# A change to a kernel

A Trainium2 kernel in raw Bass. Each change is traced through the code before it is run; then its result is given, and at the end why.

## The inputs

From the reference program:

~~~python
kernel_name = 'mk_adaln_ffn_d2_seqx_r4_2b4a86'
~~~

The reference program's inputs, by name, type and shape:

~~~text
x: float32 [2, 1024, 256]
fside_16xSxS_0: float32 [16, 1024, 1024]
cond_64: float32 [2, 64]
mask_BxS_bk0: bool [2, 1024]
L0_cond_g_in: float32 [256]
L0_cond_null_attn_bias: float32 [16]
L0_cond_Wq: float32 [256, 1024]
L0_cond_Wkv: float32 [256, 128]
L0_cond_Wo: float32 [1024, 256]
L0_cond_g_out: float32 [256]
L0_ffn_norm_weight: float32 [256]
L0_ffn_router_weight: float32 [16, 256]
L0_ffn_router_bias: float32 [16]
L0_ffn_fc1_weight: float32 [16, 1024, 256]
L0_ffn_fc1_bias: float32 [16, 1024]
L0_ffn_fc2_weight: float32 [16, 256, 1024]
L0_ffn_fc2_bias: float32 [16, 256]
L1_cond_wt: float32 [8, 256]
L1_cond_wg: float32 [8, 64]
L1_cond_w_gate: float32 [8, 256, 128]
L1_cond_w_up: float32 [8, 256, 128]
L1_cond_w_down: float32 [8, 128, 256]
L1_cond_sw_gate: float32 [256, 256]
L1_cond_sw_up: float32 [256, 256]
L1_cond_sw_down: float32 [256, 256]
L1_ffn_w_router: float32 [256, 8]
L1_ffn_w1: float32 [8, 256, 1024]
L1_ffn_b1: float32 [8, 1024]
L1_ffn_w2: float32 [8, 1024, 256]
L1_ffn_b2: float32 [8, 256]
~~~

## The kernel

This version passes the check below. Parts that the changes do not touch are left out, as marked.

~~~python
from contextlib import ExitStack
import concourse.bass as bass
from concourse import mybir
P = 128
F32 = mybir.dt.float32
I32 = mybir.dt.int32
U32 = mybir.dt.uint32
U8 = mybir.dt.uint8
BF16 = mybir.dt.bfloat16
F32R = mybir.dt.float32r
HIGH = -4096
ALU = mybir.AluOpType
# ... lines 13 to 29 left out
NSUB = 3
WIDE = SUB * NSUB
# ... lines 32 to 34 left out
WCOLS = NSUB * (HALVES * HBLK + 3)
HCOLS = NSUB * (HBLK + 3)
# ... lines 37 to 51 left out
def moe_kernel(nc, x, bias, cond, condT, mask, g_in, null_bias, wq, wkv, wo, g_out, norm_w, rw, rb,
               w1, b1, w2, b2, wt, wg, wgate, wup, wdown, wdownT, wr, v1, c1, v2, c2, out, upto="end"):
    with ExitStack() as ctx:
        def sem(name):
            return ctx.enter_context(nc.semaphore(name))
# ... lines 57 to 82 left out
        w_in = [sem(f"w_in{u}") for u in range(RING)]
        consts_done = sem("consts_done")
        x_in = sem("x_in")
# ... lines 86 to 108 left out
        wq_in, wo_in = sem("wq_in"), sem("wo_in")
# ... lines 110 to 135 left out
        att_in, mask_in, moments, rooted, zeroed, acc0_zero, mask_step, pool_step = [
            sem(n) for n in ("att_in", "mask_in", "moments", "rooted", "zeroed", "acc0_zero", "mask_step", "pool_step")]
# ... lines 138 to 203 left out
        with ExitStack() as ph:
# ... lines 205 to 208 left out
            nv2_ready, nv2_turned, nv2_kept, unseen_done, unseen_kept, wn_parts, wn_done = [
                sem(n) for n in ("nv2_ready", "nv2_turned", "nv2_kept", "unseen_done", "unseen_kept", "wn_parts", "wn_done")]
            stats_done, xn_row, xn_t, xn_col, xn_kept, kv_done, kv_kept = [
                sem(n) for n in ("stats_done", "xn_row", "xn_t", "xn_col", "xn_kept", "kv_done", "kv_kept")]
# ... lines 213 to 233 left out
            (q_proj, q_ready, null_done, q_step, bias_in, staged, comb_ready, bias_ready, s_done, sc_ready, k_step, p_ready,
             alpha_ready, t_done, pt_ready, pv_done, k_done, o_ready, ot_done, ot_ready, o_proj, q_done, f_step, f_root,
             row_turned, col_ready, lg_done, lg_row, lt_done, lt_kept, row_out, ot_high, dead_kept, dead_rows, q_staged, dead_copy) = [sem("t_" + n) for n in (
# ... lines 237 to 251 left out
            def keys_values_sp(sp):
                for s in (stats_done, xn_t, xn_kept, kv_kept):
                    sp.sem_inc(s, 1)
# ... lines 255 to 337 left out
            with nc.Block() as block:
                @block.sync
                def _(sp):
                    for s in (bias_in, pv_done, bias_ready, row_out, k_step, k_done, q_done, dead_kept, null_done):
                        sp.sem_inc(s, 1)
                    keys_values_sp(sp)
                    sp.sem_inc(ot_done, 2)
                    sp.sem_inc(o_ready, 2)
                    for s in (ot_ready, ot_high):
                        sp.sem_inc(s, 1)
                    sp.sem_inc(sc_ready, 5)
# ... lines 349 to 669 left out
        with ExitStack() as picked:
# ... lines 671 to 673 left out
            gathered0 = sem("m_gathered")
            def expert_phase(tag, src, width, dst, out_width, gidx, sidx, gates, from_row, b1t, b2t, w1t, w2t,
# ... lines 676 to 682 left out
                names = ("turned", "xt_ready", "fc1_done", "gelu_done", "fc2_done", "y_read", "yg_ready",
                         "scattered", "gi_set", "si_set", "spare_set", "warm")
                (turned, xt_ready, fc1_done, gelu_done, fc2_done, y_read, yg_ready, scattered, gi_set,
                 si_set, spare_set, warm) = [sem(f"{tag}_{n}") for n in names]
# ... lines 687 to 707 left out
                def sp_part(sp):
                    for s in (fc2_done, y_read, yg_ready):
                        sp.sem_inc(s, 1)
                    with sp.Fori(0, experts // RING - 1) as r:
                        for u in range(RING):
                            if counts is None:
                                sp.wait_ge(fc2_done, done(RING * r + u + 1))
                            else:
                                end = sp.value_load(counts[1][0:1, ds(RING * r + u, 1)], min_val=0, max_val=BLK)
                                sp.wait_ge(fc2_done, done(end))
                            load_expert_at(sp, w1t, w2t, RING * r + u + RING, u)
                def pool_part(pool):
                    def gather(j, n):
                        pool.tensor_copy(gi[:], gidx[:, ds(j, 1)] if not isinstance(j, int) else gidx[:, j:j + 1]).then_inc(gi_set, 1)
                        pool.wait_ge(gi_set, j)
                        held_here(pool, 0)
                        pool.indirect_dma_start(G[:, 0:width], None, src, bass.IndirectOffsetOnAxis(ap=gi[:], axis=0)).then_inc(gathered, 16)
# ... lines 725 to 729 left out
                    gather(1, 1)
                    def body(j, e, u):
# ... lines 732 to 735 left out
                        gather(j + 2, 2)
# ... lines 737 to 739 left out
                        pool.wait_ge(yg_ready, done(j + 1))
# ... lines 741 to 745 left out
                def pe_part(pe):
# ... lines 747 to 756 left out
                    def body(j, e, u):
                        pe.wait_ge(xt_ready, j + 1)
                        for c in range(FC):
# ... lines 760 to 762 left out
                            if c % 4 == 3:
                                ins.then_inc(fc1_done, 1)
                        turn(j + 1)
                        pe.wait_ge(y_read, done(j))
                        for c in range(FC):
                            pe.wait_ge(gelu_done, j * FC + c + 1)
                            ins = pe.matmul(pY[:, 0:D], hT[:, c], w2_sb[:, u, c], start=(c == 0), stop=(c == FC - 1))
                        ins.then_inc(fc2_done, 1)
                    per_block(pe, "pe", body, begin)
                def act_part(act):
                    def body(j, e, u):
                        act.wait_ge(fc2_done, done(j))
                        for c in range(FC):
                            if c % 4 == 0:
                                act.wait_ge(fc1_done, j * 2 + c // 4 + 1)
                            act.activation(hT[:, c], pH[:, c // 4, (c % 4) * P:(c % 4 + 1) * P], act_fn,
                                           bias=b1t[:, ds(e, 1), c]).then_inc(gelu_done, 1)
# ... lines 780 to 782 left out
                def dve_part(dve):
# ... lines 784 to 793 left out
                    def body(j, e, u):
                        dve.wait_ge(fc1_done, j * 2 + 2)
                        column(j + 1)
                        dve.wait_ge(fc2_done, done(j + 1))
                        dve.wait_ge(yg_ready, done(j))
# ... lines 799 to 804 left out
                        dve.tensor_scalar(yg[:, 0:D], yt[:], gate, None, ALU.mult).then_inc(yg_ready, 1)
                    per_block(dve, "dve", body)
                return sp_part, pool_part, pe_part, act_part, dve_part
            with ExitStack() as ph:
# ... lines 809 to 844 left out
                soft, soft_exp, gates_out, step, e_in, chunk_in, lists_in, pe_step, c_step, pr_kept, idx_set, mine_kept = [
                    sem(n) for n in ("soft", "soft_exp", "gates_out", "pick_step", "e_in", "chunk_in", "lists_in",
# ... lines 847 to 1033 left out
        before = sb("before", [P, P], into=late)
# ... lines 1035 to 1060 left out
        G = sb("nG", [SUB, NSUB, YROW], into=late)
        gk = sb("gk", [SUB, 4 * NSUB, E1], into=late)
        xh = sb("nxh", [P, KD, WIDE], F32R, into=late)
        xl = sb("nxl", [P, KD, WIDE], F32R, into=late)
        gi3 = sb("gi3", [SUB, NSUB], U32, into=late)
        si3 = sb("si3", [SUB, 2, NSUB], U32, into=late)
# ... lines 1067 to 1074 left out
        late_const, c_late, result_set, y_out = sem("late_const"), sem("c_late"), sem("result_set"), sem("y_out")
        w_hi, w_lo = sem("w_hi"), sem("w_lo")
        W_ROUND = E0 // RING
        (r_step, r_dve, r_act, r_pe, r_hot, r_tokens, tables) = [sem(f"r_{n}") for n in (
# ... lines 1079 to 1082 left out
        (gathered, turned, xh_ready, x_ready, gk_ready, scattered, gi_set, si_set) = [sem(f"n_{n}") for n in (
# ... lines 1084 to 1087 left out
        class Slots:
# ... lines 1089 to 1140 left out
                link(dve.tensor_scalar(mine, mine, ROUND, ROUND, ALU.add, ALU.subtract))
                dve.tensor_scalar(mine, mine, 1.0, None, ALU.max).then_inc(r_dve, 1)
            def pe_places(self, pe):
                pe.wait_ge(r_dve, 5 * self.hf + BLOCKS)
                pe.matmul(self.pN, blocks[:, self.hf, 0:1], ident[0:E1, 0:E1], start=True, stop=True)
                pe.matmul(self.pP, before[:], M[:].rearrange("p t e -> p (t e)"), start=True, stop=False)
                pe.matmul(self.pP, counts[:], sooner[:].rearrange("q t e -> q (t e)"), start=False, stop=False)
                if self.hf:
                    pe.matmul(self.pP, blocks[:, 0], every[:].rearrange("q t e -> q (t e)"), start=False, stop=False)
                ahead = upper if self.hf else lower
                pe.matmul(self.pP, blocks[:, self.hf], ahead[:].rearrange("q t e -> q (t e)"), start=False, stop=True).then_inc(r_pe, 1)
            def dve_places(self, dve, link):
                dve.wait_ge(r_pe, 4 * self.hf + PLACED)
                for n in range(2):
                    ins = dve.tensor_tensor(hoh[:, n].rearrange("p t e -> p (t e)"), self.pP,
                                            hoh[:, n].rearrange("p t e -> p (t e)"), ALU.mult)
                link(ins)
                dve.tensor_copy(nblk[:, self.hf], self.pN).then_inc(r_dve, 1)
                link(dve.tensor_reduce(at[:], hoh[:], AX, ALU.add))
                link(dve.tensor_scalar(block_of[:], at[:], 1.0 / SUB, 0.5 / SUB - 0.5, ALU.mult, ALU.add))
                link(dve.tensor_scalar(block_of[:], block_of[:], ROUND, ROUND, ALU.add, ALU.subtract))
                link(dve.scalar_tensor_tensor(lanes[:], block_of[:], -float(SUB), at[:], ALU.mult, ALU.add))
            def dve_hot(self, dve, n):
                dve.tensor_tensor(self.hot[:, n], repeat(column[:, 0:self.cols], HT), bcast(block_of[:, n], self.cols),
                                  ALU.is_equal).then_inc(r_hot, 1)
                dve.tensor_tensor(self.A[:, n], repeat(lane[:], HT), bcast(lanes[:, n], SUB), ALU.is_equal).then_inc(r_hot, 1)
            def pool_tokens(self, pool, n):
                pool.wait_ge(r_hot, 4 * self.hf + 2 * n + 1)
                ts = slice(self.hf * HT, (self.hf + 1) * HT)
                pool.tensor_tensor(self.tok[:, n], self.hot[:, n], bcast(token[:, ts], self.cols), ALU.mult).then_inc(r_tokens, 1)
            def dve_tokens(self, dve, n):
                dve.wait_ge(r_hot, 4 * self.hf + 2 * n + 1)
                ts = slice(self.hf * HT, (self.hf + 1) * HT)
                dve.tensor_tensor(self.tok[:, n], self.hot[:, n], bcast(token[:, ts], self.cols), ALU.mult).then_inc(r_tokens, 1)
            def pe_find(self, pe):
                pe.wait_ge(r_hot, 4 * self.hf + 4)
                pe.wait_ge(r_tokens, 2 * self.hf + 2)
                for n in range(2):
                    for t in range(HT):
                        ins = pe.matmul(self.pM, self.A[:, n, t], self.tok[:, n, t], start=(n == 0 and t == 0),
                                        stop=(n == 1 and t == HT - 1))
                ins.then_inc(r_pe, 1)
            def dve_tables(self, dve, link):
                cols = slice(0, self.cols)
                dve.wait_ge(r_pe, 4 * self.hf + FOUND)
                if self.hf:
                    link(dve.tensor_tensor(found[:], found[:], self.pM, ALU.add))
                else:
                    link(dve.tensor_copy(found[:, cols], self.pM))
                link(dve.tensor_scalar(tok1[:, cols], found[:, cols], 1.0, 0.0, ALU.subtract, ALU.max))
                link(dve.tensor_scalar(empty[:, cols], found[:, cols], 0.0, None, ALU.is_equal))
# ... lines 1192 to 1203 stand in the diff
            for k in range(KD):
                for n in range(NSUB):
                    ins = pe.transpose(pX[:, k, n * SUB:(n + 1) * SUB], G[:, n, k * P:(k + 1) * P], ident[0:SUB, 0:SUB])
            ins.then_inc(turned, 1)
        def columns_high(act, pX, j):
            act.wait_ge(turned, j + 1)
            act.activation(xh[:], pX[:, :, 0:WIDE], ACT.Copy).then_inc(xh_ready, 1)
            slot = ds((j % 4) * NSUB, NSUB) if not isinstance(j, int) else slice((j % 4) * NSUB, (j % 4 + 1) * NSUB)
            act.activation(gk[:, slot], G[:, :, D:YROW], ACT.Copy).then_inc(gk_ready, 1)
        def columns_low(dve, pX, j):
            dve.wait_ge(xh_ready, j + 1)
            dve.tensor_tensor(xl[:], pX[:, :, 0:WIDE], xh[:], ALU.subtract).then_inc(x_ready, 1)
        def weights_of(r):
            return r if r < E1 else 2 * E1 - 2 - r
        SPLITS = 2 * E1 - 1
        with ExitStack() as dense:
            NCH, CH = 4, 512
            TC = CH // P
            GU = 2 * KD * M1
            STEPS = [(e, c) for e in range(2) for c in range(NCH)]
            STEPS += [(e, 2 * hf + c) for hf in range(HALVES) for e in range(2, EG) for c in range(2)]
            FIRST_HALF = 2 * NCH + 2 * E1
            GROUPS = [0, 1] + HALVES * list(range(2, EG))
            first_of = [0, NCH] + [2 * NCH + 2 * n for n in range(HALVES * E1)]
            group_at = [s // NCH if s < 2 * NCH else 2 + (s - 2 * NCH) // 2 for s in range(len(STEPS))]
            LAST = len(STEPS) - 1
            dparts = sb("dparts", [P, EG, 2, YROW], F32R, into=dense)
            gparts = sb("gparts", [P, 2, 2, GU], F32R, into=dense)
            gw = sb("gw", [P, 2, GU], into=dense)
            sums_at = next_at()
            sums = sb("sums", [P, T, D + 1], into=dense)
            hidh = sb("hidh", [P, 2, CH], F32R, into=dense)
            lg = sb("lg2", [P, T, E1], into=dense)
            oh = sb("oh", [P, 2, T, E1], into=dense)
            best2 = sb("best2", [P, 2, T], into=dense)
            red = sb("red", [P, 2, T], into=dense)
            scr = sb("scr", [P, T, E1], into=dense)
            den = sb("den", [P, 2, T], into=dense)
            wt_sb = sb("wt_sb", [P, KD, E1], into=dense)
            wr_sb = sb("wr_sb", [P, KD, E1], into=dense)
            wg_sb = sb("wg_sb", [DH, 2 * E1], into=dense)
            cT = sb("cT", [DH, B], into=dense)
            cond_bias = sb("cond_bias", [2 * E1, B], into=dense)
            router = sb("router", [P, KD, 2 * E1], F32R, into=dense)
            spent = sums[:].rearrange("p t d -> p (t d)")
            half = TC * (D + 1)
            hid = spent[:, 0:2 * CH].rearrange("p (u n) -> p u n", u=2)
            lT = spent[0:2 * E1, 2 * half:2 * half + 2 * CH].rearrange("p (u n) -> p u n", u=2)
            ga, lk = [spent[:, half + n * CH:half + (n + 1) * CH] for n in range(2)]
            hidl = over("hidl", [P, 2, CH], F32R, sums_at + 4 * (T * (D + 1) - 2 * CH))
            wdT = scratch2[:, 0:EG * KD * M1].rearrange("p (e k m) -> p e k m", e=EG, k=KD)
# ... lines 1255 to 1265 left out
            sums_in = [sem(f"f_sums_in{c}") for c in range(NCH)]
            gw_in = [sem(f"gw_in{u}") for u in range(2)]
            (f_in, wd_in, draw_in, f_step, f_pe, f_act, f_exp, row_ready, x_turned, x_high,
             x_low, router_low, lg_done, lt_ready, back) = [sem(f"f_{n}") for n in (
# ... lines 1270 to 1274 left out
            (g_kept, g_split, d_kept, d_split, up_done, ga_ready, lk_ready, hid_ready, hi_ready, lo_ready, down_done,
             acc_done) = [sem(f"d_{n}") for n in (
# ... lines 1277 to 1284 left out
            with nc.Block() as block:
# ... lines 1286 to 1308 left out
                def _(pool):
# ... lines 1310 to 1327 left out
                    rest_up(0)
                    pool.iota(lane[:], pattern=[[1, SUB]], base=0, channel_multiplier=0,
                              allow_small_or_imprecise_dtypes=True).then_inc(late_const, 1)
                    pool.iota(column[:], pattern=[[1, WCOLS]], base=-NSUB, channel_multiplier=0,
                              allow_small_or_imprecise_dtypes=True).then_inc(late_const, 1)
                    pool.iota(token[:], pattern=[[P, T]], base=1, channel_multiplier=1,
                              allow_small_or_imprecise_dtypes=True).then_inc(late_const, 1)
                    pool.iota(spare[:], pattern=[[0, WCOLS // NSUB], [SUB, NSUB]], base=B * N, channel_multiplier=1,
                              allow_small_or_imprecise_dtypes=True).then_inc(late_const, 1)
                    pool.affine_select(out=before[:], in_=ones[:], compare_op=ALU.is_ge, fill=0.0, base=-1,
                                       pattern=[[1, P]], channel_multiplier=-1).then_inc(late_const, 1)
                    def diagonal(to, base, wait, width):
                        pool.wait_ge(late_const, wait)
                        pool.affine_select(out=to, in_=to, compare_op=ALU.not_equal, fill=1.0, base=base,
                                           pattern=[[-1, width]], channel_multiplier=1).then_inc(late_const, 1)
                    def step_consts(s):
                        n = 16 + 2 * s
                        if s < HT - 1:
                            diagonal(sooner[:].rearrange("q t e -> q (t e)"), (s + 1) * E1, n, TE)
                            diagonal(totals[:], -s * E1, n + 1, E1)
                        else:
                            diagonal(totals[:], -s * E1, n, E1)
                            pool.affine_select(out=lower[:], in_=lower[:], compare_op=ALU.is_ge, fill=0.0, base=-1,
                                               pattern=[[0, HT], [1, E1]], channel_multiplier=-1).then_inc(late_const, 1)
                            pool.affine_select(out=upper[:], in_=upper[:], compare_op=ALU.is_ge, fill=0.0, base=-1,
                                               pattern=[[0, HT], [-1, E1]], channel_multiplier=1).then_inc(late_const, 1)
                    rest_down(0)
                    for s in range(LAST + 1):
                        e, c = STEPS[s]
                        pool.wait_ge(hi_ready, s + 1)
                        if s >= 2:
                            pool.wait_ge(down_done, 4 * s - 4)
                        pool.tensor_tensor(hidl[:, s % 2], hid[:, s % 2], hidh[:, s % 2], ALU.subtract).then_inc(lo_ready, 1)
                        if s == 1:
                            rest_up(1)
                        for g in range(2, len(GROUPS)):
                            if first_of[g] - 3 == s:
                                rest_up(g)
                        if s == 2 or 6 <= s < FIRST_HALF - 2 and s % 2 == 0:
                            rest_down(1 if s == 2 else GROUPS[group_at[s + 2]])
                        if 3 <= s < 3 + HT:
                            step_consts(s - 3)
                        if s == FIRST_HALF + 8:
                            slots.pool_tokens(pool, 0)
                        if s == FIRST_HALF + 9:
                            slots.pool_tokens(pool, 1)
                        part = s - FIRST_HALF
                        if 0 <= part < 8:
                            pool.wait_ge(w_hi, part // 2 + 1)
                            k, at8 = part % 4 // 2, slice((part % 2) * 512, (part % 2 + 1) * 512)
                            high, low, raw = ((w1h[0], w1l[0], raw1[0]), (w2h[0], w2l[0], raw2[0]))[part // 4]
# ... lines 1379 to 1388 stand in the diff
                @block.tensor
                def _(pe):
                    def rows_are(c):
                        pe.wait_ge(row_ready, TC * c + TC)
                    def turn_x(c):
                        for k in range(KD):
                            for i in range(TC):
                                ins = pe.transpose(places[c][:, k, i * P:(i + 1) * P], x_sb[:, TC * c + i, k * P:(k + 1) * P], ident[:])
                        ins.then_inc(x_turned, 1)
                    def logits(c):
                        if c >= 2:
                            pe.wait_ge(lt_ready, c - 1)
                        cs = slice(CH * c, CH * c + CH)
                        for n in range(2):
                            for k in range(KD):
                                ins = pe.matmul(pl[0:2 * E1, c % 2], router[:, k], xparts[:, n, k, cs],
                                                start=(n == 0 and k == 0), stop=(n == 1 and k == KD - 1))
                        ins.then_inc(lg_done, 1)
                    def logits_back(c):
                        pe.wait_ge(lt_ready, c + 1)
                        for i in range(TC):
                            t = TC * c + i
                            ins = pe.transpose(pb[:, t * 2 * E1:(t + 1) * 2 * E1], lT[:, c % 2, i * P:(i + 1) * P],
                                               ident[0:2 * E1, 0:2 * E1])
                        ins.then_inc(back, 1)
                    def up(s):
                        g, c = group_at[s], STEPS[s][1]
                        chunk = slice(c * CH, (c + 1) * CH)
                        if s == first_of[g]:
                            pe.wait_ge(g_split, g + 1)
                        if s >= 2:
                            pe.wait_ge(hid_ready, s - 1)
                        for n, pp in ((1, pU[:, s % 2]), (0, pG[:])):
                            if n == 0 and s >= 1:
                                pe.wait_ge(ga_ready, s)
                            for k in range(KD):
                                cs = slice((n * KD + k) * M1, (n * KD + k + 1) * M1)
                                for wn, xn in ((0, 1), (1, 0), (0, 0)):
                                    ins = pe.matmul(pp, gparts[:, g % 2, wn, cs], xparts[:, xn, k, chunk],
                                                    start=(k == 0 and (wn, xn) == (0, 1)), stop=(k == KD - 1 and (wn, xn) == (0, 0)))
                        ins.then_inc(up_done, 1)
                    def down(s):
                        e = STEPS[s][0]
                        pe.wait_ge(lo_ready, s + 1)
                        for j in range(4):
                            if s >= 1:
                                pe.wait_ge(acc_done, 4 * (s - 1) + j + 1)
                            for hn, wn in ((hidl, 0), (hidh, 1), (hidh, 0)):
                                ins = pe.matmul(pY[:, j, 0:YROW], hn[:, s % 2, j * P:(j + 1) * P], dparts[:, e, wn],
                                                start=(hn is hidl), stop=(hn is hidh and wn == 0))
                            ins.then_inc(down_done, 1)
# ... lines 1440 to 1463 left out
                    for s in range(LAST + 1):
                        if s < 2:
                            pe.wait_ge(x_low, s + 3)
                        if s + 2 <= LAST:
# ... lines 1468 to 1489 left out
                    pe.wait_ge(hid_ready, LAST + 1)
# ... lines 1491 to 1494 left out
                def _(act):
# ... lines 1496 to 1520 left out
                    for s in range(LAST + 1):
# ... lines 1522 to 1566 left out
                def _(dve):
# ... lines 1568 to 1639 left out
                    dve.wait_ge(back, NCH)
                    link(dve.tensor_copy(lg[:], both[:, :, 0]))
                    link(dve.tensor_tensor(lg[:], lg[:], both[:, :, 1], ALU.add))
                    link(dve.tensor_reduce(red[:, 0], lg[:], AX, ALU.max))
                    link(dve.tensor_tensor(lg[:], lg[:], bcast(red[:, 0], E1), ALU.subtract))
                    dve.wait_ge(late_const, 4)
                    for s in range(LAST + 1):
                        e, c = STEPS[s]
                        if s + 2 <= LAST:
                            hidden(s + 2)
                        for j in range(4):
                            t = TC * c + j
                            dve.wait_ge(down_done, 4 * s + j + 1)
                            dve.scalar_tensor_tensor(xc[:, t], pY[:, j, 0:YROW], W[:, t, e:e + 1], xc[:, t],
                                                     ALU.mult, ALU.add).then_inc(acc_done, 1)
                        if s < 7:
                            gates(s)
                        part = s - FIRST_HALF
                        if part == -1:
                            dve.wait_ge(acc_done, 4 * FIRST_HALF)
                            slots.dve_first(dve, slot_link)
                        if part == 0:
                            slots.dve_second(dve, slot_link)
                        if part == 3:
                            slots.dve_probs(dve, slot_link)
                        if part == 4:
                            slots.dve_blocks(dve, slot_link)
                        if part == 6:
                            slots.dve_places(dve, slot_link)
                        if part in (7, 8):
                            slots.dve_hot(dve, part - 7)
                        if part == 11:
                            slots.dve_tables(dve, slot_link)
                    columns_low(dve, pU[:], 0)
        if upto == "y":
            return
        with ExitStack() as ph:
            w2h.append(sb("w2h1", [P, KD, F0], F32R, into=ph)[:])
            w2l.append(sb("w2l1", [P, KD, F0], F32R, into=ph)[:])
            h_at = next_at()
            h = sb("nh", [P, FC, WIDE], into=ph)
            hh = sb("nhh", [P, FC, WIDE], F32R, into=ph)
            hl = over("nhl", [P, FC, WIDE], F32R, h_at)
            yT = sb("nyT", [P, KD, WIDE], into=ph)
            yg = sb("nyg", [SUB, 2, NSUB, D], into=ph)
            A1 = sb("A1", [P, 2, HT, SUB], into=ph)
            hot1 = sb("hot1", [P, 2, HT, WCOLS], into=ph)
            tok1s = xc[:, 0:HT].rearrange("p t d -> p (t d)")[:, 0:2 * HT * WCOLS].rearrange("p (n t c) -> p n t c", n=2, t=HT)
            pX = ps("npX", [P, 2, 512], ph)
            pZ = ps("npZ", [P, 2, 512], ph)
            pH = ps("npH", [P, 2, 512], ph)
# ... lines 1691 to 1698 stand in the diff
            DRAINED = (4, 9, 13)
            def per_block(eng, name, body):
                reg = eng.alloc_register(f"n_{name}")
                eng.reg_mov(reg, 0)
                for q, (hf, e) in enumerate(VISITS):
                    if q == E1:
                        eng.wait_ge(tables, 2)
                    n = eng.value_load(nblk[0:1, hf, e:e + 1], min_val=1, max_val=HBLK)
                    body(eng.snap(reg), q, True)
                    eng.reg_add(reg, reg, 1)
                    with eng.If(n > 1):
                        with eng.Fori(1, n):
                            body(eng.snap(reg), q, False)
                            eng.reg_add(reg, reg, 1)
                return eng.snap(reg)
            with nc.Block() as block:
                @block.sync
                def _(sp):
                    sp.sem_inc(gelu_done, FC)
                    for s in (fc2_done, y_biased):
                        sp.sem_inc(s, 1)
                    for r in range(2, SPLITS):
                        if r >= RING:
                            sp.wait_ge(w_lo, 2 * (r - RING) + 2)
                        load_expert(sp, v1, v2, weights_of(r), r % RING)
                    sp.wait_ge(y_out, 32)
                @block.gpsimd
                def _(pool):
                    def places_of(j, hf, u):
                        pool.tensor_copy(si3[:, u], sidx[:, hf, ds(j * NSUB, NSUB)]).then_inc(si_set, 1)
                    def scatter(j, u):
                        pool.wait_ge(scattered, j * (16 * NSUB) + 16)
                        pool.wait_ge(yg_ready, j + 1)
                        pool.wait_ge(si_set, j + 1)
                        held_here(pool, 2).then_inc(landed, 1)
                        for n in range(NSUB):
                            pool.indirect_dma_start(result, bass.IndirectOffsetOnAxis(ap=si3[:, u, n:n + 1], axis=0), yg[:, u, n], None,
                                                    bounds_check=B * N - 1, oob_is_err=False,
                                                    compute_op=ALU.add).then_inc(scattered, 16)
                    def next_free(j):
                        pool.wait_ge(turned, j + 1)
                        pool.wait_ge(gk_ready, j + 1)
                        pool.wait_ge(gathered, j * (16 * NSUB) + 16 * NSUB)
                        held_here(pool, 1)
                    pool.wait_ge(gk_ready, 1)
                    pool.wait_ge(gathered, 16 * NSUB)
                    gather(pool, 1, 0)
                    def body(j, q, first):
                        hf = 0 if q < E1 - 2 else 1
                        if q == LAST_VISIT:
                            if not first:
                                next_free(j)
                                gather(pool, j + 1, hf)
                                pool.wait_ge(scattered, j * (16 * NSUB) + 16)
                                held_here(pool, 3)
                            places_of(j, hf, q % 2)
                            scatter(j, q % 2)
                            return
                        if first and q == E1 - 2:
                            pool.wait_ge(tables, 2)
                            pool.wait_ge(y_out, 32)
                        if not first:
                            pool.wait_ge(scattered, j * (16 * NSUB) + 16)
                            held_here(pool, 3)
                        places_of(j, hf, q % 2)
                        next_free(j + 1)
                        gather(pool, j + 2, hf)
                        scatter(j, q % 2)
                        if first and q in DRAINED:
                            pool.drain()
                    blocks_done = per_block(pool, "pool", body)
                    places_of(blocks_done, 1, 2 * E1 % 2)
                    scatter(blocks_done, 2 * E1 % 2)
                    pool.wait_ge(scattered, blocks_done * (16 * NSUB) + 16 * NSUB + 16)
                    held_here(pool, 1)
# ... lines 1774 to 1786 stand in the diff
                        if first:
                            pe.wait_ge(w_lo, 2 * r + 1)
                        pe.wait_ge(x_ready, j + 1)
                        if first and q in (1, 2, 3, 6):
                            pe.wait_ge(yg_ready, j)
                        for c in range(FC):
                            pe.wait_ge(gelu_done, j * FC + c + 1 + FC - HBANKS if c >= HBANKS else j * FC + FC)
                            for k in range(KD):
                                cs = slice(c * P, (c + 1) * P)
                                pe.matmul(pH[:, c % HBANKS, 0:WIDE], w1l[u][:, k, cs], xh[:, k], start=(k == 0), stop=False)
                                pe.matmul(pH[:, c % HBANKS, 0:WIDE], w1h[u][:, k, cs], xl[:, k], start=False, stop=False)
                                ins = pe.matmul(pH[:, c % HBANKS, 0:WIDE], w1h[u][:, k, cs], xh[:, k], start=False, stop=(k == KD - 1))
                            ins.then_inc(fc1_done, 1)
                            if first and c == 0:
                                if q == 1:
                                    slots.pe_count(pe)
                                if q == 2:
                                    slots.pe_totals(pe)
                                if q == 3:
                                    slots.pe_places(pe)
                                if q == 6:
                                    slots.pe_find(pe)
                        if first and q == 1:
                            pe.wait_ge(r_act, 2 + COPIED)
                        if first and q in (2, 3):
                            pe.wait_ge(r_dve, 5 + (BLOCKS if q == 2 else READ))
                        if first and q == 6:
                            pe.wait_ge(tables, 2)
                        turn_back(j)
                        turn(pe, pX, j + 1)
                        if first:
                            pe.wait_ge(w_lo, 2 * r + 2)
                        for c in range(FC):
                            if c % 2 == 0:
                                pe.wait_ge(h_ready, j * (FC // 2) + c // 2 + 1)
                            for k in range(KD):
                                a, cs = c // (FC // KD), slice(c % (FC // KD) * D + k * P, c % (FC // KD) * D + (k + 1) * P)
                                pe.matmul(pY[:, k, 0:WIDE], w2l[u][:, a, cs], hh[:, c], start=(c == 0), stop=False)
                                pe.matmul(pY[:, k, 0:WIDE], w2h[u][:, a, cs], hl[:, c], start=False, stop=False)
                                ins = pe.matmul(pY[:, k, 0:WIDE], w2h[u][:, a, cs], hh[:, c], start=False, stop=(c == FC - 1))
                        ins.then_inc(fc2_done, 1)
                    total = per_block(pe, "pe", body)
                    pe.wait_ge(x_ready, total + 1)
                    turn_back(total)
                @block.scalar
                def _(act):
                    def first_high(r):
                        act.wait_ge(w_in[r % RING], 32 * (W_ROUND + 1 + r // RING))
                        act.activation(w1h[r % 2], raw1[r % RING], ACT.Copy).then_inc(w_hi, 1)
                    def second_high(r):
                        act.activation(w2h[r % 2], raw2[r % RING], ACT.Copy).then_inc(w_hi, 1)
                    def gated(j, e, u, first):
                        slot = (j + 3) % 4
                        act.wait_ge(y_turned, j + 1)
                        if first:
                            act.wait_ge(landed, j)
                        else:
                            act.wait_ge(scattered, j * (16 * NSUB) + 16)
                        for n in range(NSUB):
                            ins = act.activation(yg[:, u, n], pZ[0:SUB, n // 2, (n % 2) * D:(n % 2 + 1) * D], ACT.Copy,
                                                 scale=gk[:, ds(slot * NSUB + n, 1), e:e + 1].rearrange("p a e -> p (a e)"))
                        ins.then_inc(yg_ready, 1)
                    def body(j, q, first):
                        e = VISITS[q][1]
                        if first and q == 1:
                            slots.act_exp(act)
                            slots.act_counts(act)
                        for c in range(FC):
                            act.wait_ge(fc1_done, j * FC + c + 1)
                            act.activation(h[:, c], pH[:, c % HBANKS, 0:WIDE], ACT.Gelu_apprx_tanh,
                                           bias=c1_sb[:, e, c:c + 1]).then_inc(gelu_done, 1)
                        columns_high(act, pX, j + 1)
                        split = first and q + 1 < 2 * E1 and split_of[q + 1] != split_of[q]
                        if split:
                            act.wait_ge(fc2_done, j + 1)
                            first_high(split_of[q + 1])
                        gated(j, VISITS[max(q - 1, 0)][1] if first else e, q % 2, first)
                        if split:
                            second_high(split_of[q + 1])
                        if first and q == 2:
                            slots.rows_out(act)
                        act.wait_ge(fc2_done, j + 2)
                        for k in range(KD):
                            ins = act.activation(yT[:, k], pY[:, k, 0:WIDE], ACT.Identity, bias=c2_sb[:, e, k:k + 1])
                        ins.then_inc(y_biased, 1)
                    gated(per_block(act, "act", body), VISITS[-1][1], 2 * E1 % 2, True)
                @block.vector
                def _(dve):
                    def slot_link(ins):
                        slot_steps[0] += 1
                        ins.then_inc(r_step, 1)
                        dve.wait_ge(r_step, slot_steps[0])
                    def low_first(r):
                        dve.wait_ge(w_hi, 2 + 2 * r + 1)
                        dve.tensor_tensor(w1l[r % 2], raw1[r % RING], w1h[r % 2], ALU.subtract).then_inc(w_lo, 1)
# ... lines 1882 to 1888 stand in the diff
                            slots.dve_second(dve, slot_link)
                        if first and q == 1:
                            slots.dve_probs(dve, slot_link)
                        if first and q == 2:
                            slots.dve_blocks(dve, slot_link)
                        if first and q == 3:
                            slots.dve_places(dve, slot_link)
                        if first and q == 6:
                            slots.dve_tables(dve, slot_link)
                        for p in range(FC // 2):
                            two = slice(2 * p, 2 * p + 2)
                            dve.wait_ge(gelu_done, j * FC + 2 * p + 2 + FC)
                            dve.tensor_copy(hh[:, two], h[:, two]).then_inc(hh_ready, 1)
                            dve.wait_ge(hh_ready, j * (FC // 2) + p + 1)
                            dve.tensor_tensor(hl[:, two], h[:, two], hh[:, two], ALU.subtract).then_inc(h_ready, 1)
                        columns_low(dve, pX, j + 1)
                        if first and q + 1 < 2 * E1 and split_of[q + 1] != split_of[q]:
                            low_first(split_of[q + 1])
                            low_second(split_of[q + 1])
                        if first and q in (3, 4):
                            slots.dve_hot(dve, q - 3)
                            slots.dve_tokens(dve, q - 3)
                    per_block(dve, "dve", body)
        late.close()
_OUTS = [((B, N, D), "float32")]
def kernel(**i):
    import numpy as np
    import concourse.bacc as bacc
    from concourse.bass_utils import run_bass_kernel_spmd as run
    halves = lambda w: w.reshape(D, 2, M1).transpose(1, 0, 2)
    cols = lambda w: w.reshape(KD, P, -1).transpose(1, 0, 2)
    laid = {
        "x": i["x"], "bias": i["fside_16xSxS_0"], "cond": i["cond_64"], "condT": i["cond_64"].T,
        "mask": i["mask_BxS_bk0"].reshape(1, B * N),
        "g_in": i["L0_cond_g_in"].reshape(KD, P).T, "null_bias": i["L0_cond_null_attn_bias"].reshape(1, H),
        "wq": i["L0_cond_Wq"], "wkv": i["L0_cond_Wkv"], "wo": i["L0_cond_Wo"],
        "g_out": i["L0_cond_g_out"].reshape(1, D), "norm_w": i["L0_ffn_norm_weight"].reshape(1, D),
        "rw": cols(np.asarray(i["L0_ffn_router_weight"]).T), "rb": i["L0_ffn_router_bias"].reshape(1, E0),
        "w1": i["L0_ffn_fc1_weight"].transpose(0, 2, 1), "b1": i["L0_ffn_fc1_bias"].reshape(E0, FC, P).transpose(2, 0, 1),
        "w2": i["L0_ffn_fc2_weight"].transpose(0, 2, 1), "b2": i["L0_ffn_fc2_bias"].reshape(1, E0 * D),
        "wt": cols(np.asarray(i["L1_cond_wt"]).T), "wg": i["L1_cond_wg"].T,
        "wgate": np.concatenate([halves(i["L1_cond_sw_gate"]), i["L1_cond_w_gate"]]),
        "wup": np.concatenate([halves(i["L1_cond_sw_up"]), i["L1_cond_w_up"]]),
        "wdown": np.concatenate([i["L1_cond_sw_down"].reshape(2, M1, D), i["L1_cond_w_down"]]),
        "wdownT": np.concatenate([i["L1_cond_sw_down"].reshape(2, M1, D), i["L1_cond_w_down"]]).reshape(EG, M1, KD, P).transpose(3, 0, 2, 1),
        "wr": cols(i["L1_ffn_w_router"]), "v1": i["L1_ffn_w1"],
        "c1": i["L1_ffn_b1"].reshape(E1, FC, P).transpose(2, 0, 1),
        "v2": i["L1_ffn_w2"], "c2": i["L1_ffn_b2"].reshape(E1, KD, P).transpose(2, 0, 1),
    }
    nc = bacc.Bacc("TRN2", target_bir_lowering=False, num_devices=1)
    arrays, args = {}, []
# ... lines 1940 to 1948 left out
~~~

## The check

Each version is built for the chip and then run in the instruction-level simulator with its race detector on. The run must end, and the outputs must be finite and agree with the reference within bounds. A version can fail by a data race, a semaphore race, a deadlock, NaN or inf, wrong values, a read of memory that it has not written, or a refusal by the build. The simulator fills memory that was never written with NaN and refuses most reads of bytes that still belong to an earlier tile. The race detector takes semaphore waits and drains, with what follows from them, as order. Queue order serves between TensorE's matmuls and transposes, except in the row-tile case below; on another engine it does not order a compute instruction's write after an earlier compute instruction's read, whatever the distance. It also counts as data races, when nothing orders them, two engines on one PSUM bank and 32-partition quadrant, reads included; two matmuls from different row tiles of one tiling mode into one bank and quadrant; and two Pool instructions in which different Q7 cores both read or both write the same 16 partitions, the cores being counted from each operand's start partition. A wait on an engine's compute instruction covers its earlier compute instructions. Most reads of SBUF or PSUM bytes last written under another tensor's name are refused, padding included.

## Change 1, to the kernel above

~~~diff
--- before.py
+++ after.py
@@ -1192,12 +1192,14 @@
                 link(dve.tensor_copy(gidx[:, self.hf, cols], tok1[:, cols]))
                 link(dve.tensor_tensor(empty[:, cols], empty[:, cols], spare[:, cols], ALU.mult))
                 dve.tensor_tensor(sidx[:, self.hf, cols], empty[:, cols], tok1[:, cols], ALU.add).then_inc(tables, 1)
-        def gather(pool, j, hf):
+        def gather(pool, j, hf, lanes_now=range(NSUB)):
             cols = slice((j + 1) * NSUB, (j + 2) * NSUB) if isinstance(j, int) else ds((j + 1) * NSUB, NSUB)
             pool.tensor_copy(gi3[:], gidx[:, hf, cols]).then_inc(gi_set, 1)
             pool.wait_ge(gi_set, j + 1)
             held_here(pool, 0)
-            for n in range(NSUB):
+            gather_rows(pool, lanes_now)
+        def gather_rows(pool, lanes_now):
+            for n in lanes_now:
                 pool.indirect_dma_start(G[:, n], None, ytab, bass.IndirectOffsetOnAxis(ap=gi3[:, n:n + 1], axis=0)).then_inc(gathered, 16)
         def turn(pe, pX, j):
             pe.wait_ge(gathered, j * (16 * NSUB) + 16 * NSUB)
@@ -1379,10 +1381,12 @@
                             ins = pool.tensor_tensor(low[:, k, at8], raw[:, k, at8], high[:, k, at8], ALU.subtract)
                             if part % 4 == 3:
                                 ins.then_inc(w_lo, 1)
-                        if s == LAST:
+                        if s == LAST - 1:
                             pool.wait_ge(tables, 1)
                             pool.wait_ge(y_out, 16)
-                            gather(pool, 0, 0)
+                            gather(pool, 0, 0, range(NSUB - 1))
+                        if s == LAST:
+                            gather_rows(pool, [NSUB - 1])
                             pool.dma_start(held[:, 1:2], ones[:, 0:1]).then_inc(scattered, 16)
                     pool.wait_ge(scattered, 16)
                     held_here(pool, 2)
@@ -1691,8 +1695,8 @@
             pY = ps("npY", [P, 2, 512], ph)
             slots = Slots(1, pZ[:, 1, D:2 * D], A1, hot1, tok1s)
             HBANKS = 2
-            (fc1_done, gelu_done, hh_ready, h_ready, fc2_done, y_biased, y_turned, yg_ready, y_zero, landed) = [sem(f"n_{n}") for n in (
-                "fc1_done", "gelu_done", "hh_ready", "h_ready", "fc2_done", "y_biased", "y_turned", "yg_ready", "y_zero", "landed")]
+            (fc1_done, gelu_done, hh_ready, h_ready, fc2_done, y_biased, y_turned, yg_ready, landed) = [sem(f"n_{n}") for n in (
+                "fc1_done", "gelu_done", "hh_ready", "h_ready", "fc2_done", "y_biased", "y_turned", "yg_ready", "landed")]
             VISITS = [(0, e) for e in range(E1)] + [(1, E1 - 1 - e) for e in range(E1)]
             split_of = [q if q < E1 else q - 1 for q in range(2 * E1)]
             LAST_VISIT = 2 * E1 - 1
@@ -1774,13 +1778,12 @@
                 @block.tensor
                 def _(pe):
                     def turn_back(j):
-                        pe.wait_ge(y_biased, j + 1)
+                        pe.wait_ge(y_biased, j + 2)
                         for n in range(NSUB):
                             for k in range(KD):
                                 ins = pe.transpose(pZ[0:SUB, n // 2, (n % 2) * D + k * P:(n % 2) * D + (k + 1) * P],
                                                    yT[:, k, n * SUB:(n + 1) * SUB], ident[:])
                         ins.then_inc(y_turned, 1)
-                    pe.wait_ge(y_zero, 1)
                     def body(j, q, first):
                         r = split_of[q]
                         u = r % 2
@@ -1882,7 +1885,7 @@
                     def low_second(r):
                         dve.wait_ge(w_hi, 2 + 2 * r + 2)
                         dve.tensor_tensor(w2l[r % 2], raw2[r % RING], w2h[r % 2], ALU.subtract).then_inc(w_lo, 1)
-                    dve.memset(yT[:], 0.0).then_inc(y_zero, 1)
+                    dve.memset(yT[:], 0.0).then_inc(y_biased, 1)
                     slots.dve_first(dve, slot_link)
                     def body(j, q, first):
                         if first and q == 0:
~~~

### Trace

1. The diff, in order.
 - `gather` takes `lanes_now`; its DMA loop moves into `gather_rows` (G, gi3, `gathered`).
 - Dense Pool loop: at `s == LAST - 1` the waits on `tables` and `y_out` and a gather of lanes 0 and 1; at `s == LAST` lane 2 and the held DMA.
 - Semaphore `y_zero` goes from both tuples.
 - `turn_back(j)` waits `y_biased` for j + 2 instead of j + 1, and PE loses `pe.wait_ge(y_zero, 1)`.
 - DVE's memset of yT increments `y_biased` instead of `y_zero`.

2. Helper text. With the default `range(NSUB)`, `gather(pool, 1, 0)` and `gather(pool, j + 2, hf)` issue the same three DMAs as before. The closure names G, gi3, ytab and gathered are as before. Operands keep the shape `gi3[:, n:n + 1]`, so legality on Pool does not change.

3. Sizes of the loop. `STEPS` has 8 + HALVES * (EG - 2) * 2 entries, and `first_of` forces EG - 2 = E1. VISITS shows two halves, so LAST = 4*E1 + 7, FIRST_HALF = 8 + 2*E1, and LAST - 1 is part 2*E1 - 2. `DRAINED` reaches 13, and `q == 6` finishes the second tables before the wait at q == E1, so E1 is at least 7. With E1 = 8, FIRST_HALF = 24, LAST = 39, LAST - 1 = 38 (part 14).

4. Can the earlier wait on `tables` deadlock? DVE increments it in `dve_tables` at part 11, s = 35. At s = 38 Pool has already issued the subtraction with `lo_ready` for step 38 (value 39), since that line stands above the gather. DVE at s = 35 needs `down_done` up to 4*35 + 4, hence lo_ready 36, already given. `dve_tables` also needs PE's FOUND, whose place is left out. PE's down(37) needs acc_done of step 36, which DVE gives only after the tables, so in the passing code PE must issue the find before it passes that point. That needs at most lo_ready 38, and Pool has issued 39. With E1 = 7, LAST - 1 is part 12 and lo_ready for part 12 is out; down(part 13) would again need acc of part 12, after the tables. No cycle.

5. And `y_out >= 16`? Its producer is `rows_out`, whose dense position is left out. Only lo_ready for LAST is withheld by the earlier wait, and that feeds only `down(LAST)`. The second phase issues rows after the probabilities and before the places; dense has the probabilities at part 3. Nothing printed ties the dense rows to down(LAST): up(LAST) is issued at PE step LAST - 2 by the `s + 2` pattern. DVE's `hidden(LAST)` sits at s = LAST - 2 as well, ahead of its accumulation. No printed line closes a cycle.

6. Lane 2 apart from its index copy. At LAST - 1 the copy into gi3 increments gi_set to 1, Pool waits for 1, then `held_here(pool, 0)` and lanes 0 and 1 follow. At LAST the lane 2 DMA reads gi3[:, 2:3] with no new wait. It is on the same issuing engine, later than a wait already met, so the copy has completed. In between, Pool only runs hi_ready and down_done waits and the hidl subtraction, which touch neither gi3 nor G. `gather_rows` does not repeat held_here; its body is left out, but the data order needed here rests on the gi_set wait.

7. Is gi3 overwritten, or G read, too early? `gathered` receives 16 + 16 at LAST - 1 and 16 at LAST, 48 in all. `turn(pe, pX, 0)` waits 0*48 + 48, so only all three transfers meet it. The Trainium skill's DMA page warns that in-flight DMAs sharing a semaphore can pass an intermediate value early; 48 is the full total, so no partial count is used. The next gi3 copy, in `gather(pool, 1, 0)`, comes after `pool.wait_ge(gathered, 16 * NSUB)`. The source rows and tables are waited for before lane 0, and lane 2 inherits that. The held DMA still gives scattered 16, awaited after the loop.

8. Tuples. Left: fc1_done, gelu_done, hh_ready, h_ready, fc2_done, y_biased, y_turned, yg_ready, landed, nine. Right: the same nine strings. The two printed uses of y_zero are both gone.

9. `y_biased` counts. SP gives 1, DVE's memset 1, and each ACT body 1. turn_back(0) needs 2; turn_back(1) needs 3 = 2 + body 0; turn_back(7) needs 9 = 2 + seven bodies; the final turn_back(total) needs total + 2. All are reached exactly.

10. Could another increment stand in for the memset's? ACT's body 0 increments only after `act.wait_ge(fc2_done, 2)`. fc2_done starts at 1 from SP, and its second comes from PE's body 0 after turn_back(0). So when turn_back(0) waits for 2, only SP's and DVE's increments exist, and both are needed in either order. For turn_back(1), ACT's body 1 increment needs fc2_done 3, which follows turn_back(1). The same argument holds at every j, so each value has one set of sources and the wait is unambiguous.

11. yT itself. The memset writes it, and turn_back(0) transposes it after y_biased 2. ACT's first write of yT follows fc2_done 2, which follows turn_back(0) on PE, so both memset and transposes are ordered before it. Zeros are still what visit 0 transposes.

12. What else did the y_zero wait cover? It covered DVE's work before the memset, notably reads of PSUM reused by pH, pX and pY. PE's first body still waits `x_ready >= 1`, incremented by `columns_low(dve, pU[:], 0)`, the last DVE instruction of the dense block, before any matmul of body 0. That covers the same earlier DVE instructions. The memset touches only yT, which pH matmuls do not read, and pZ's first write sits behind y_biased 2. Transpose operands are unchanged.

13. Weighing: the riskiest new point is the shared y_biased counter, and it is closed by `act.wait_ge(fc2_done, j + 2)` with the PE order turn_back then fc2_done. The early Pool wait is closed by lo_ready being issued before it; the left-out row output keeps a small doubt. No fault stands, so the forecast is a pass.

Verdict before the run: it passes the check (chance of passing: 90 in 100).

### Result

The version passed the check. It also gave the right result on a Trainium2 chip.

## Why change 1 passed

A near version failed with a semaphore race:

~~~text
SemaphoreRace: PE (I-8871) increments semaphore 249:n_fc2_done from 1 to 2 and is not ordered after Activation (I-14227)'s wait for it >= 1, which can be met by SP (I-5873) (incremented it to 1) and also by this update: on hardware the wait may pass after either.
~~~

From that version to this one:

~~~diff
--- before.py
+++ after.py
@@ -1720,5 +1720,6 @@
                 def _(sp):
                     sp.sem_inc(gelu_done, FC)
-                    sp.sem_inc(fc2_done, 1)
+                    for s in (fc2_done, y_biased):
+                        sp.sem_inc(s, 1)
                     for r in range(2, SPLITS):
                         if r >= RING:
@@ -1778,5 +1779,5 @@
                 def _(pe):
                     def turn_back(j):
-                        pe.wait_ge(y_biased, j + 1)
+                        pe.wait_ge(y_biased, j + 2)
                         for n in range(NSUB):
                             for k in range(KD):
~~~

The weakest place is the merged `y_biased` counter, because PE's wait on it also has to carry SP's start-up work. SP runs `for s in (fc2_done, y_biased): sp.sem_inc(s, 1)`, with `fc2_done` first. DVE's memset adds the other early increment. ACT's first `y_biased` increment stands behind `act.wait_ge(fc2_done, j + 2)`, here 2, which PE supplies only after `turn_back(0)`. So `pe.wait_ge(y_biased, j + 2)` at j = 0 needs both SP's and DVE's increments. It therefore orders PE after the memset of yT and after SP's increment of `fc2_done` to 1.

The near version had no SP increment of `y_biased` and waited for j + 1, so the memset alone met turn_back(0). SP's `gelu_done` increment precedes `fc2_done` and does not cover it. PE's body 0 could then increment `fc2_done` before SP did. ACT's wait for at least 1, likely `act.wait_ge(fc2_done, j + 1)` in the first split, could be met by either, as the message says for I-5873 and I-8871.

The rule is the message's: a wait must not be meetable by different increments that nothing orders. In the kernel before the change `y_biased` >= 1 came from SP and the memset had its own `y_zero`.

The trace in hindsight. The forecast was right. Steps 9 to 11 decided it: the counts 2, 3, 9 and total + 2 recompute, and both early increments are needed at j = 0. Step 10 takes it that "fc2_done starts at 1 from SP" without asking what orders PE's increment after SP's; the near version's message shows that this order was a real risk. The code closes it through SP's issue order and `y_biased` >= 2. Step 5, and the find's position in step 4, rested on left-out lines; step 5's placing of up(LAST) was a guess from a pattern. The pass settles that the earlier waits on `tables` and `y_out` do not deadlock.

To carry over. When start-up increments are merged into one semaphore or a wait on it is renumbered, check which other increments by the same engine that wait also ordered, such as SP's `fc2_done` issued just before `y_biased`, and whether another engine's later increment could meet a wait in their place.
